# A change to a kernel

A Trainium2 kernel in raw Bass. Each change is traced through the code before it is run; then its result is given, and at the end why.

## The inputs

From the reference program:

~~~python
kernel_name = 'mk_gnn_preln_d4_gnn_r8_7ad552'
~~~

The reference program's inputs, by name, type and shape:

~~~text
x: float32 [12500, 48]
src: int32 [212500]
dst: int32 [212500]
edge_attr_40: float32 [212500, 40]
edge_weight: float32 [212500]
edge_weight1: float32 [212500, 1]
node_type_119: int32 [12500]
node_vec: float32 [12500]
L1_gnn_W1: float32 [48, 40]
L1_gnn_b1: float32 [48]
L1_gnn_W2: float32 [48, 48]
L1_gnn_b2: float32 [48]
L1_gnn_emb: float32 [119, 32]
L1_gnn_adaptW: float32 [32, 32]
L1_gnn_gamma: float32 [48]
L1_gnn_beta: float32 [48]
~~~

## The kernel

This version passes the check below. Parts that the changes do not touch are left out, as marked.

~~~python
import concourse.bass as bass
from concourse import mybir
from contextlib import ExitStack
N = 12500
C = 48
E = 212500
R = 40
NEL = 119
GE = 32
P = 128
NB_BITS = 7
NB = -(-N // P)
NPAD = NB * P
NBW = NB + 2
# ... lines 15 to 23 left out
GW = G * P
AHEAD = 3
DEPTH = GB
LEAD = DEPTH - 2
TI = T + LEAD * G
PARTS = 3
# ... lines 30 to 36 stand in the diff
CLEARED = NR // CLEARS
CLEARED_P = 66
CUTOFF = 6.0
LN_EPS = 1e-5
BIG = 2.0 ** 100
LAYERS = 2
# ... lines 43 to 45 left out
def gnn_kernel(nc, x, dst_cols, src_cols, dst_rows, src_rows, w_cols, logit_cols, logit_rows,
               attr_t, type_row, mult, w1_t, b1, w2e, emb, emb_t, adapt_t, gamma, beta, out):
# ... lines 48 to 53 left out
    X_AXIS = mybir.AxisListType.X
    ds = bass.ds
    with ExitStack() as ctx:
        def sb(name, shape, dt=f32):
            return ctx.enter_context(nc.sbuf_tensor(name, shape, dt))
        def sem(name):
            return ctx.enter_context(nc.semaphore(name))
# ... lines 61 to 63 left out
        table2 = dram("table2", (NPAD, CS))
        table3 = [dram(f"table3_{k}", (NPAD, C)) for k in range(LAYERS)]
        sums = [dram(f"sums{k}", (NR, CS)) for k in range(K)]
# ... lines 67 to 69 left out
        nodes = sb("nodes", [P, NB, C])
        h = sb("h", [P, NB, C])
        acc = sb("acc", [P, NBW, CS])
        table = sb("table", [P, NBW, PARTS, CT], bf16)
        embq = table[:, :, :, :].rearrange("p b k c -> p (b k c)")[:, 0:NBW * PARTS * GE].rearrange("p (b k c) -> p b k c", k=PARTS, c=GE)
        scratch = sb("scratch", [P, NB * CS + 16])
# ... lines 76 to 79 left out
        lg = sb("lg", [P, TI])
# ... lines 81 to 84 left out
        segmax = sb("segmax", [P, NBW])
        multc = sb("multc", [P, NB])
        gammab = sb("gammab", [P, C])
# ... lines 88 to 104 left out
        gate = sb("gate", [P, 2, G, CS])
        prod = sb("prod", [P, 2, G, CS])
        rest = sb("rest", [P, G, CS])
        parts = sb("parts", [P, 2, G, PARTS, CS], bf16)
        dup = sb("dup", [P, G])
        dmp = sb("dmp", [P, G])
# ... lines 111 to 116 stand in the diff
        junk = scratch[:, GW:2 * GW]
        def ps(name, shape):
            return ctx.enter_context(nc.psum_tensor(name, shape, f32))
        psum_acc = ctx.enter_context(nc.psum_tensor("psum_acc", [P, 2, 512], f32))
        psum_exp = [ps(f"psum_exp{r}", [P, 512]) for r in range(2)]
        psum_mlp = [ps(f"psum_mlp{r}", [P, 512]) for r in range(2)]
        psum_comb = [ps(f"psum_comb{r}", [P, 512]) for r in range(2)]
        zc = scratch[0:NEL, 0:ZR * ZB * P].bitcast(i32).rearrange("p (r n) -> p r n", r=ZR)
        zhot = scratch[0:NEL, ZR * ZB * P:(ZR + 2) * ZB * P].rearrange("p (r n) -> p r n", r=2)
# ... lines 126 to 129 left out
        stat = sb("stat", [P, 4, NB])
        tbl_flat = table[:, :, :, :].rearrange("p b k c -> p (b k c)").bitcast(f32)
        acc_flat = acc[:, :, :].rearrange("p b c -> p (b c)")
# ... lines 133 to 147 left out
        def layernorm_relu(link, nv, s_var, s_std, turn, src, dst, mul=None, room=None, made=None):
            squares = scratch[:, 0:NB * C].rearrange("p (b c) -> p b c", c=C) if room is None else room
# ... lines 150 to 155 left out
            for b in range(0, NB, step):
                link(nv.tensor_tensor(squares, dst[:, b:b + step, :], dst[:, b:b + step, :], ALU.mult))
                link(nv.tensor_reduce(out=v[:, b:b + step], in_=squares, axis=X_AXIS, op=ALU.add))
            nv.tensor_scalar(v, v, 1.0 / C, LN_EPS, ALU.mult, ALU.add).then_inc(s_var, 1)
            nv.wait_ge(s_std, turn + 1)
            link(nv.reciprocal(r, stat[:, 3, :]))
            if mul is None:
                for b in range(0, NB, NB // 2):
                    half = dst[:, b:b + NB // 2, :]
                    last = nv.scalar_tensor_tensor(out=half, in0=half, scalar=0.0,
                                                   in1=r[:, b:b + NB // 2].unsqueeze(2).to_broadcast([P, NB // 2, C]),
                                                   op0=ALU.max, op1=ALU.mult)
                    if made is None:
                        link(last)
                    else:
                        last.then_inc(made, 1)
# ... lines 172 to 177 stand in the diff
            link(nv.tensor_copy(to[:, :, 1, :], left))
            link(nv.tensor_tensor(to[:, :, 2, :], left, to[:, :, 1, :], ALU.subtract))
        def std(act, s_var, s_std, turn):
            act.wait_ge(s_var, turn + 1)
            nc.scalar.activation(stat[:, 3, :], stat[:, 1, :], ACT.Sqrt).then_inc(s_std, 1)
        def chain(eng, name):
            s, n = sem(name), [0]
            def link(instruction):
                n[0] += 1
                instruction.then_inc(s, 1)
                eng.wait_ge(s, n[0])
            return link
        def table_out(sp, s_made, s_landed, dram_table, src):
            half = src.shape[1] // 2
            for k in range(2):
                sp.wait_ge(s_made, k + 1)
                sp.dma_start(dram_table.rearrange("(p b) c -> p (b c)", p=P)[:, k * half:(k + 1) * half],
                             src[:, k * half:(k + 1) * half]).then_inc(s_landed, 16)
            sp.wait_ge(s_landed, 32)
        nv = nc.vector
# ... lines 198 to 204 left out
        s_var = sem("s_var"); s_std = sem("s_std")
# ... lines 206 to 208 left out
        with nc.Block() as block:
            @block.sync
            def _(sp):
                sp.dma_start(int_a, src_cols).then_inc(s_ints, 16)
                sp.dma_start(int_b, dst_cols).then_inc(s_ints, 16)
                sp.dma_start(dr_i, dst_rows.rearrange("(q j) e -> q (j e)", j=GS)).then_inc(s_rowints, 16)
                sp.dma_start(sr_i, src_rows.rearrange("(q j) e -> q (j e)", j=GS)).then_inc(s_rowints, 16)
                sp.dma_start(w[:, 0:T], w_cols).then_inc(s_w, 16)
                sp.dma_start(nodes[:, :, :].rearrange("p b c -> p (b c)"), x).then_inc(s_x, 16)
                sp.dma_start(lg[:, 0:T], logit_cols).then_inc(s_lg, 16)
                sp.wait_ge(s_srowd, 1)
                for k in range(2):
                    sp.dma_start(rows16_dram[k].rearrange("(q j) e -> q (j e)", j=GS), rows16[:, k, :]).then_inc(s_srowout, 16)
                sp.wait_ge(s_ranged, 1)
                sp.dma_start(ranges_dram, idx[0:QS, 0:2 * GS]).then_inc(s_rangeout, 16)
                sp.wait_ge(s_rangeout, 16)
                sp.dma_start(ranges[0:1, :], ranges_dram.rearrange("q j -> (q j)").unsqueeze(0)).then_inc(s_rangein, 16)
                sp.wait_ge(s_rangein, 16)
                sp.wait_ge(s_srowout, 32)
                sp.wait_ge(s_lg, 16)
            @block.gpsimd
            def _(pool):
                nc.gpsimd.iota(iota[:, :], pattern=[[1, NBW * P]], base=0, channel_multiplier=0).then_inc(s_consts, 1)
                nc.gpsimd.memset(lower[:, :], 1.0).then_inc(s_consts, 1)
                pool.wait_ge(s_consts, 2)
                nc.gpsimd.affine_select(out=lower[:, :], in_=lower[:, :], compare_op=ALU.is_gt, fill=0.0,
                                        base=0, pattern=[[-1, P]], channel_multiplier=1).then_inc(s_consts, 1)
            @block.scalar
            def _(act):
                act.dma_start(multc[:, :], mult).then_inc(s_small, 16)
                act.dma_start(gammab[:, :], gamma.partition_broadcast(P)).then_inc(s_small, 16)
                act.dma_start(betab[:, :], beta.partition_broadcast(P)).then_inc(s_small, 16)
                act.dma_start(w1s[:, :], w1_t).then_inc(s_small, 16)
                act.dma_start(b1s[:, :], b1).then_inc(s_small, 16)
                act.dma_start(w2s[:, :], w2e).then_inc(s_small, 16)
                act.dma_start(ea[:, 0:GE], emb).then_inc(s_small, 16)
                act.dma_start(embts[:, :], emb_t).then_inc(s_small, 16)
                act.dma_start(adapts[:, :], adapt_t).then_inc(s_small, 16)
                act.wait_ge(s_small, 9 * 16)
            @block.vector
            def _(dve):
# ... lines 250 to 267 left out
                nv.scalar_tensor_tensor(out=rows16[:, 1, :], in0=sr_i, scalar=float(NB),
                                        in1=tmp, op0=ALU.mult, op1=ALU.add).then_inc(s_srowd, 1)
# ... lines 270 to 279 left out
                nv.memset(stat[:, 3, 1:2], 0.0).then_inc(s_ranged, 1)
        with nc.Block() as block:
            @block.sync
            def _(sp):
                sp.wait_ge(s_zout, ZT)
                sp.dma_start(by_partition(table0, (C, C0)), embst).then_inc(s_embout, 16)
                for k in range(2):
                    sp.wait_ge(s_h0, k + 1)
                    sp.dma_start(by_partition(table0, (0, C))[:, k * NB // 2:(k + 1) * NB // 2, :],
                                 h[:, k * NB // 2:(k + 1) * NB // 2, :]).then_inc(s_table0, 16)
                sp.wait_ge(s_table0, 32)
                sp.wait_ge(s_embout, 16)
            @block.gpsimd
            def _(pool):
                nc.gpsimd.iota(int_a[:, 0:1], pattern=[[0, 1]], base=0, channel_multiplier=1).then_inc(s_consts, 1)
                nc.gpsimd.iota(int_a[:, 1:1 + NBW], pattern=[[P, NBW]], base=0, channel_multiplier=1).then_inc(s_consts, 1)
                nc.gpsimd.iota(int_a[:, 1 + NBW:2 + NBW], pattern=[[0, 1]], base=TRASH, channel_multiplier=1).then_inc(s_consts, 1)
                pool.wait_ge(s_typec, 1)
                for q in range(ZT):
                    pool.wait_ge(s_zin[q % ZR], 16 * (q // ZR + 1))
                    if q >= 2:
                        pool.wait_ge(s_zmm, q - 1)
                    nc.gpsimd.tensor_scalar(zhot[:, q % 2, :], zc[:, q % ZR, :], typec[0:NEL, 0:1], None,
                                            ALU.is_equal).then_inc(s_zhot, 1)
            @block.vector
            def _(dve):
# ... lines 306 to 326 left out
                nv.tensor_scalar(a, a, -PI / CUTOFF, PI / 2, ALU.mult, ALU.add).then_inc(s_sinin, 1)
# ... lines 328 to 335 left out
            def _(pe):
                nc.tensor.matmul(psum_mlp[0][0:NEL, 0:GE], embts[:, :], adapts[:, :], start=True, stop=True).then_inc(s_eamm, 1)
                pe.wait_ge(s_ea, 1)
                for q in range(ZT):
                    pe.wait_ge(s_zhot, q + 1)
                    if q >= 2:
                        pe.wait_ge(s_zout, q - 1)
                    for b in range(ZB):
                        last = nc.tensor.matmul(psum_exp[q % 2][:, b * 2 * GE:(b + 1) * 2 * GE],
                                                zhot[:, q % 2, b * P:(b + 1) * P], ea[:, :], start=True, stop=True)
                    last.then_inc(s_zmm, 1)
            @block.scalar
            def _(act):
                for q in range(min(ZR, ZT)):
                    act.dma_start(zc[:, q, :], type_row[0, q * ZB * P:(q + 1) * ZB * P].partition_broadcast(NEL)).then_inc(s_zin[q], 16)
                for q in range(ZT):
                    if q == ZT - 2:
                        act.wait_ge(s_sinin, 1)
                        nc.scalar.activation(cw[:, :], int_a.bitcast(f32), ACT.Sin).then_inc(s_sin, 1)
                    act.wait_ge(s_zmm, q + 1)
                    pv = psum_exp[q % 2][:, 0:ZB * 2 * GE].rearrange("p (b c) -> p b c", c=2 * GE)
                    nc.scalar.copy(embst[:, q * ZB:(q + 1) * ZB, :], pv[:, :, 0:GE])
                    nc.scalar.copy(embq32[:, q * ZB:(q + 1) * ZB, :], pv[:, :, GE:2 * GE]).then_inc(s_zout, 1)
                    if q == 5:
                        std(act, s_var, s_std, 0)
                    if q + ZR < ZT:
                        act.dma_start(zc[:, q % ZR, :], type_row[0, (q + ZR) * ZB * P:(q + ZR + 1) * ZB * P].partition_broadcast(NEL)).then_inc(s_zin[q % ZR], 16)
# ... lines 363 to 394 left out
        def first_pass(name, src_table, cols, weights):
# ... lines 396 to 406 left out
            with nc.Block() as block:
                @block.gpsimd
                def _(pool):
                    def gather(g, j):
                        pool.wait_ge(s_idx, g + 1)
                        pool.sem_inc(s_seen, 1)
                        for u in range(j % RING * G, (j % RING + 1) * G):
                            pool.indirect_dma_start(
                                out=rows[:, u, 0:width], out_offset=None, in_=src_table,
                                in_offset=bass.IndirectOffsetOnAxis(ap=idx[:, u:u + 1], axis=0)).then_inc(s_rows[j % RING], 16)
                    with pool.Fori(0, TURNS) as i:
                        for j in range(GB):
                            gather(i * GB + j, j)
                    gather(NG, NG)
                @block.sync
                def _(sp):
# ... lines 423 to 425 left out
                    def store_hidden(g, par):
                        sp.wait_ge(s_hid, g + 3)
                        sp.sem_inc(s_seen, 1)
                        sp.dma_start(hid_dram[:, ds(g * GW, GW)], hid[0:C, par, :]).then_inc(s_hidout[par], 16)
                    def load_pair(i, peeled):
                        for j in range(2):
                            sp.wait_ge(s_mlp1, i * 2 + (j + 1))
                            sp.sem_inc(s_seen, 1)
                            sp.dma_start(attr[j % 2], attr_t[:, ds((i * 2 + j) * GW, GW)]).then_inc(s_attr[j % 2], 16)
                            sp.wait_ge(s_free, i * 2 + (j + RING - 1))
                            sp.sem_inc(s_seen, 1)
                            sp.dma_start(drow[:, j % 2, :], rows16_dram[0, ds(i * 2 + j, 1), :].squeeze(0).partition_broadcast(P)).then_inc(s_bcast[j % 2], 16)
                            sp.dma_start(lrow[:, j % 2, :], logit_rows[ds(i * 2 + j, 1), :].squeeze(0).partition_broadcast(P)).then_inc(s_bcast[j % 2], 16)
# ... lines 439 to 452 left out
                    sp.wait_ge(s_cleared, K * CLEARS * 16)
                @block.scalar
                def _(act):
                    def stage(slot, column):
                        nc.scalar.copy(idx[:, slot * G:(slot + 1) * G], srow[:, ds(column, G)]).then_inc(s_idx, 1)
                    def part0(g, par):
                        act.wait_ge(s_prod32, g + 1)
                        act.sem_inc(s_seen, 1)
                        nc.scalar.copy(parts[:, par, :, 0, 0:cols], prod[:, par, :, 0:cols]).then_inc(s_part0, 1)
                    def part1(g, par):
                        act.wait_ge(s_rest, g + 1)
                        act.sem_inc(s_seen, 1)
                        nc.scalar.copy(parts[:, par, :, 1, 0:cols], rest[:, :, 0:cols]).then_inc(s_part1, 1)
# ... lines 466 to 480 left out
                    with act.Fori(0, TURNS) as i:
                        spans = load_ranges(act, i)
                        for j in range(GB):
                            act.wait_ge(s_bcast[j % 2], i * (16 * GB) + 32 * (j // 2 + 1))
                            act.sem_inc(s_seen, 1)
                            with act.Fori(*spans[j]) as k:
# ... lines 487 to 489 left out
                                nc.scalar.activation(pen[:, :], drow[:, j % 2, :], ACT.Abs, scale=BIG, bias=far[:, ds(k, 1)]).then_inc(s_pen, 1)
# ... lines 491 to 507 left out
                def _(dve):
                    nv.memset(clear, 0.0).then_inc(s_zero, 1)
                    nv.memset(acc_flat, 0.0).then_inc(s_clear, 1)
# ... lines 511 to 516 left out
                    def leave(g, par):
                        dve.wait_ge(s_part0, g + 1)
                        nv.tensor_tensor(rest[:, :, 0:cols], prod[:, par, :, 0:cols], parts[:, par, :, 0, 0:cols], ALU.subtract).then_inc(s_rest, 1)
                    def part2(g, par):
                        dve.wait_ge(s_part1, g + 1)
                        nv.tensor_tensor(parts[:, par, :, 2, 0:cols], rest[:, :, 0:cols], parts[:, par, :, 1, 0:cols], ALU.subtract).then_inc(s_part2, 1)
                    leave(0, 0)
                    with dve.Fori(0, TURNS) as i:
                        spans = load_ranges(dve, i)
                        for j in range(GB):
# ... lines 527 to 530 left out
                            with dve.Fori(*spans[j]) as k:
# ... lines 532 to 537 left out
                                nv.tensor_scalar(onet[:, :], drow[:, j % 2, :], node[:, ds(k, 1)], None, ALU.is_equal).then_inc(s_onet, 1)
# ... lines 539 to 541 left out
                                nv.tensor_tensor_reduce(out=junk, in0=lrow[:, j % 2, :], in1=pen[:, :], scale=1.0, scalar=-BIG,
                                                        op0=ALU.subtract, op1=ALU.max, accum_out=wmax[:, :]).then_inc(s_wmax, 1)
                                dve.wait_ge(s_added, win)
                                dve.wait_ge(s_mm, win)
                                nv.tensor_tensor(acc[:, ds(k, 1), 0:cols].rearrange("p b c -> p (b c)"), acc[:, ds(k, 1), 0:cols].rearrange("p b c -> p (b c)"),
                                                 psum_acc[:, 0, 0:cols], ALU.add).then_inc(s_added, 1)
# ... lines 548 to 560 left out
                def _(pe):
                    pe.sem_inc(s_mlp1, 2)
                    pe.reg_mov(wn_pe, 1)
                    with pe.Fori(0, TURNS) as i:
                        spans = load_ranges(pe, i)
                        for j in range(GB):
# ... lines 567 to 577 left out
                            with pe.Fori(*spans[j]) as k:
                                win = pe.snap(wn_pe)
                                pe.wait_ge(s_hot, win)
                                for u in range(G):
                                    for q in range(PARTS):
                                        last = nc.tensor.matmul(psum_acc[:, 0, 0:cols], onehot[:, u, :], parts[:, j % 2, u, q, 0:cols],
# ... lines 584 to 586 left out
                                for u in range(G):
                                    for q in range(PARTS):
                                        last = nc.tensor.matmul(psum_exp[j % 2][:, u * GE:(u + 1) * GE], onet[:, u * P:(u + 1) * P],
                                                                embq[:, ds(k, 1), q, :].rearrange("p b c -> p (b c)"),
                                                                start=False, stop=False)
                                last.then_inc(s_exp, 1)
# ... lines 593 to 599 stand in the diff
            s_weighed = sem(name + "_weighed")
            s_flushed = sem(name + "_flushed")
            arrived = order * TURNS * 16 * G
            with nc.Block() as block:
                @block.gpsimd
                def _(pool):
                    with pool.Fori(0, TURNS) as i:
                        for j in range(GB):
                            pool.wait_ge(s_idx, i * GB + (j + 1))
                            pool.sem_inc(s_seen, 1)
                            for u in range(j * G, (j + 1) * G):
                                pool.indirect_dma_start(
                                    out=ring[:, u, 0:cols], out_offset=None, in_=src_table,
                                    in_offset=bass.IndirectOffsetOnAxis(ap=idx[:, u:u + 1], axis=0)).then_inc(s_landed_rows[j], 16)
                @block.scalar
                def _(act):
                    def stage(slot, column):
                        nc.scalar.copy(idx[:, slot * G:(slot + 1) * G], srow[:, ds(column, G)]).then_inc(s_idx, 1)
                    for j in range(LEAD):
                        stage(j, j * G)
                    with act.Fori(0, TURNS) as i:
                        for j in range(GB):
                            act.wait_ge(s_done, i * GB + (j + 1))
                            act.sem_inc(s_seen, 1)
                            stage((j + LEAD) % DEPTH, i * U + (j + LEAD) * G)
                            act.wait_ge(s_landed_rows[j], i * (16 * G) + (arrived + 16 * G))
                            act.sem_inc(s_seen, 1)
                            for u in range(G):
                                last = nc.scalar.activation(ring[:, j * G + u, 0:cols], ring[:, j * G + u, 0:cols], ACT.Copy,
                                                            scale=weights[:, ds(i * U + (j * G + u), 1)])
# ... lines 630 to 635 stand in the diff
                    dve.sem_inc(s_done, 1)
                    if order == 0:
                        dve.sem_inc(s_kept, 1)
                        dve.reg_mov(wn_dve, 1)
# ... lines 640 to 646 stand in the diff
                                         psum_acc[:, ds((win + 1) & 1, 1), 0:cols].rearrange("p r c -> p (r c)"), ALU.add).then_inc(s_made, 1)
                    with dve.Fori(0, TURNS) as i:
                        spans = load_ranges(dve, i)
                        for j in range(GB):
                            dve.reg_mov(room_dve, dve.snap(wn_dve))
                            with dve.Fori(*spans[j]) as k:
# ... lines 653 to 655 left out
                                nv.tensor_tensor(hot[:, j % 2, :, :],
                                                 iota[:, ds(k * P, P)].unsqueeze(1).to_broadcast([P, G, P]),
                                                 dstf[:, ds(i * U + j * G, G)].unsqueeze(2).to_broadcast([P, G, P]),
# ... lines 659 to 666 left out
                def _(pe):
# ... lines 668 to 670 left out
                    with pe.Fori(0, TURNS) as i:
                        spans = load_ranges(pe, i)
                        for j in range(GB):
                            pe.wait_ge(s_weighed, i * GB + (j + 1))
                            pe.sem_inc(s_seen, 1)
                            with pe.Fori(*spans[j]) as k:
# ... lines 677 to 679 left out
                                pe.wait_ge(s_spread, win)
                                for u in range(G):
                                    last = nc.tensor.matmul(psum_acc[:, ds(win & 1, 1), 0:cols].rearrange("p r c -> p (r c)"),
                                                            hot[:, j % 2, u, :], ring[:, j * G + u, 0:cols],
                                                            start=(u == 0), stop=(u == G - 1))
# ... lines 685 to 708 stand in the diff
        s_onet1 = sem("l1_onet")
        s_closed1 = sem("l1_closed")
        s_exp1 = sem("l1_exp")
        s_mlp = sem("l1_mlp")
        s_gate = sem("l1_gate")
# ... lines 714 to 717 left out
        s_scat = [sem(f"l1_scat{c}") for c in range(K)]
# ... lines 719 to 721 left out
        with nc.Block() as block:
            @block.sync
            def _(sp):
                with sp.Fori(0, TURNS) as i:
                    for j in range(GB):
                        g = i * GB + j
                        sp.wait_ge(s_mlp, g + 1)
                        sp.sem_inc(s_seen, 1)
                        sp.dma_start(hid[0:C, j % 2, :], hid_dram[:, ds(g * GW, GW)]).then_inc(s_hidin[j % 2], 16)
                        sp.wait_ge(s_msg, g + 1)
                        sp.sem_inc(s_seen, 1)
                        sp.dma_start(drow[:, j % 2, :], rows16_dram[0, ds(g, 1), :].squeeze(0).partition_broadcast(P)).then_inc(s_in[j % 2], 16)
                        sp.dma_start(srcrow[:, j % 2, :], rows16_dram[1, ds(g, 1), :].squeeze(0).partition_broadcast(P)).then_inc(s_in[j % 2], 16)
                sp.wait_ge(s_mlp, NG + 1)
                sp.sem_inc(s_hidin[NG % 2], 16)
            @block.vector
            def _(dve):
# ... lines 739 to 741 left out
                def leave(g, par):
                    dve.wait_ge(s_p0, g + 1)
                    nv.tensor_tensor(rest[:, :, :], prod[:, par, :, :], parts[:, par, :, 0, :], ALU.subtract).then_inc(s_r, 1)
                def part2(g, par):
                    dve.wait_ge(s_p1, g + 1)
                    nv.tensor_tensor(parts[:, par, :, 2, :], rest[:, :, :], parts[:, par, :, 1, :], ALU.subtract).then_inc(s_p2, 1)
                def turn(i, peeled):
                    spans = load_ranges(dve, i)
                    for j in range(GB):
# ... lines 751 to 754 left out
                        with dve.Fori(*spans[j]) as k:
# ... lines 756 to 758 left out
                            nv.tensor_scalar(onet[:, :], drow[:, j % 2, :], node[:, ds(k, 1)], None, ALU.is_equal).then_inc(s_onet1, 1)
# ... lines 760 to 763 left out
                        for u in range(G):
                            nv.tensor_scalar(same[:, j % 2, u, :], srcrow[:, j % 2, u * P:(u + 1) * P],
                                             srow[:, ds(i * U + (j * G + u), 1)], None, ALU.is_equal).then_inc(s_same, 1)
# ... lines 767 to 770 left out
                        for u in range(G):
                            nv.tensor_tensor_reduce(out=onehot[:, u, 0:P], in0=same[:, j % 2, u, :], in1=lower[:, :], scale=1.0, scalar=0.0,
                                                    op0=ALU.mult, op1=ALU.max, accum_out=dup[:, u:u + 1]).then_inc(s_dup, 1)
# ... lines 774 to 776 left out
                        nv.scalar_tensor_tensor(out=dmp[:, :], in0=srow[:, ds(i * U + j * G, G)], scalar=trash[:, 0:1],
                                                in1=dup[:, :], op0=ALU.subtract, op1=ALU.mult).then_inc(s_dmp, 1)
# ... lines 779 to 783 left out
                        nv.tensor_tensor(prod[:, j % 2, :, :], gate[:, j % 2, :, :], ph[:, :, 0:CS], ALU.mult).then_inc(s_msg, 1)
                        dve.wait_ge(s_dmp, g + 1)
                        dve.wait_ge(s_landed, g + (RING - 1))
                        nv.tensor_tensor(idx[:, j % RING * G:(j % RING + 1) * G], srow[:, ds(i * U + j * G, G)], dmp[:, :],
                                         ALU.subtract).then_inc(s_idx1, 1)
# ... lines 789 to 794 left out
            def _(pe):
# ... lines 796 to 815 left out
                def turn(i, peeled):
# ... lines 817 to 842 left out
            def _(act):
                act.sem_inc(s_out, 2)
                act.sem_inc(s_gate, 2)
                def part0(g, par):
                    act.wait_ge(s_msg, g + 3)
                    act.sem_inc(s_seen, 1)
                    nc.scalar.copy(parts[:, par, :, 0, :], prod[:, par, :, :]).then_inc(s_p0, 1)
                def part1(g, par):
                    act.wait_ge(s_r, g + 1)
                    act.sem_inc(s_seen, 1)
                    nc.scalar.copy(parts[:, par, :, 1, :], rest[:, :, :]).then_inc(s_p1, 1)
                def hand_over(g, slot):
# ... lines 855 to 857 left out
                    nc.scalar.activation(rows[:, slot * G:(slot + 1) * G, 0:CS],
                                         psum_comb[slot % 2][:, 0:G * CS].rearrange("p (g c) -> p g c", c=CS), ACT.Copy).then_inc(s_out, 1)
                def turn(i, peeled):
# ... lines 861 to 882 left out
            def _(pool):
                pool.sem_inc(s_landed, RING)
                def turn(i, peeled):
                    for j in range(GB):
# ... lines 887 to 891 left out
                        for u in range(j * G, (j + 1) * G):
                            c, slot = u % K, u % (RING * G)
                            if u >= K or not peeled:
                                pool.wait_ge(s_scat[c], i * (16 * U // K) + 16 * (u // K))
                                pool.sem_inc(s_seen, 1)
                            pool.indirect_dma_start(out=sums[c], out_offset=bass.IndirectOffsetOnAxis(ap=idx[:, slot:slot + 1], axis=0),
                                                    in_=rows[:, slot, 0:CS], in_offset=None, compute_op=ALU.add).then_inc(s_scat[c], 16)
                        pool.sem_inc(s_landed, 1)
                turn(0, True)
                with pool.Fori(1, TURNS) as i:
# ... lines 902 to 949 stand in the diff
            def _(sp):
                table_out(sp, s_h3, s_h3out, table3[0], h_flat)
            @block.vector
            def _(dve):
                link = chain(dve, "s_epi2_chain")
# ... lines 955 to 998 stand in the diff
    import concourse.bacc as bacc
    from concourse.bass_utils import run_bass_kernel_spmd
    def padded(a, n, fill=0):
        a = np.asarray(a)
        return np.concatenate([a, np.full((n - a.shape[0],) + a.shape[1:], fill, a.dtype)])
    def node_major(a):
        a = padded(a, NPAD)
# ... lines 1006 to 1008 left out
    last = NPAD - 1
    s, d = padded(src, ne, last), padded(dst, ne, last)
# ... lines 1011 to 1032 left out
~~~

## The check

Each version is built for the chip and then run in the instruction-level simulator with its race detector on. The run must end, and the outputs must be finite and agree with the reference within bounds. A version can fail by a data race, a semaphore race, a deadlock, NaN or inf, wrong values, a read of memory that it has not written, or a refusal by the build. The simulator fills memory that was never written with NaN and refuses most reads of bytes that still belong to an earlier tile.

## Change 1, to the kernel above

~~~diff
--- before.py
+++ after.py
@@ -30,7 +30,7 @@
 C0 = C + GE
 CS = C + 1
 CT = C + 2
-K = 8
+K = 4
 TRASH = NPAD
 NR = NPAD + P
 CLEARS = 24
@@ -111,6 +111,7 @@
         wmax = sb("wmax", [P, 1])
         warm = sb("warm", [C, 1])
         far = sb("far", [P, NBW])
+        rstd = sb("rstd", [P, NB])
         dots = sb("dots", [P, G, GE])
         adaptg = sb("adaptg", [P, G])
         pen = scratch[:, 0:GW]
@@ -172,6 +173,25 @@
             else:
                 link(nv.tensor_tensor(dst, dst, bc(r), ALU.mult))
                 link(nv.tensor_tensor(dst, dst, mul.unsqueeze(1).to_broadcast([P, NB, C]), ALU.mult))
+        halves = [slice(0, NB // 2), slice(NB // 2, NB)]
+        def spread(a, b):
+            return a[:, b].unsqueeze(2).to_broadcast([P, NB // 2, C])
+        def centre(link, nv, s_centred, src, dst):
+            s = stat[:, 0, :]
+            for b in halves:
+                link(nv.tensor_reduce(out=s[:, b], in_=src[:, b, :], axis=X_AXIS, op=ALU.add))
+                link(nv.tensor_scalar(s[:, b], s[:, b], 1.0 / C, None, ALU.mult))
+                nv.tensor_tensor(dst[:, b, :], src[:, b, :], spread(s, b), ALU.subtract).then_inc(s_centred, 1)
+        def variance(link, nv, s_squared, s_var, turn, squares):
+            v = stat[:, 1, :]
+            for r, b in enumerate(halves):
+                nv.wait_ge(s_squared, 2 * turn + r + 1)
+                link(nv.tensor_reduce(out=v[:, b], in_=squares[:, b, :], axis=X_AXIS, op=ALU.add))
+            nv.tensor_scalar(v, v, 1.0 / C, LN_EPS, ALU.mult, ALU.add).then_inc(s_var, 1)
+        def square(act, s_centred, s_squared, turn, dst, squares):
+            for r, b in enumerate(halves):
+                act.wait_ge(s_centred, 2 * turn + r + 1)
+                nc.scalar.activation(squares[:, b, :], dst[:, b, :], ACT.Square).then_inc(s_squared, 1)
         def split(link, to, x, left):
             link(nv.tensor_copy(to[:, :, 0, :], x))
             link(nv.tensor_tensor(left, x, to[:, :, 0, :], ALU.subtract))
@@ -593,7 +613,7 @@
                                 pe.reg_add(wn_pe, wn_pe, 1)
                             nc.tensor.matmul(psum_exp[j % 2][:, 0:G * GE], zeros[0:1, 0:P], zeros[0:1, 0:G * GE],
                                              start=False, stop=True).then_inc(s_closed, 1)
-        def light_pass(order, name, src_table, cols, weights):
+        def light_pass(order, name, src_table, cols, weights, total, before=None):
             s_idx = sem(name + "_idx")
             s_done = sem(name + "_done")
             s_clear = sem(name + "_clear")
@@ -630,6 +650,8 @@
                             last.then_inc(s_weighed, 1)
                 @block.vector
                 def _(dve):
+                    if before is not None:
+                        before(dve)
                     nv.memset(acc_flat, 0.0).then_inc(s_clear, 1)
                     nv.memset(psum_acc[:, :, 0:CS], 0.0).then_inc(s_clear, 1)
                     dve.wait_ge(s_clear, 2)
@@ -640,7 +662,7 @@
                     dve.reg_mov(before_dve, NB)
                     def keep(win, s_made):
                         k = dve.snap(before_dve, min_val=0, max_val=NB)
-                        block_acc = acc[:, ds(k, 1), 0:cols].rearrange("p b c -> p (b c)")
+                        block_acc = total[:, ds(k, 1), 0:cols].rearrange("p b c -> p (b c)")
                         dve.wait_ge(s_kept, win)
                         dve.wait_ge(s_picked, win + 1)
                         nv.tensor_tensor(block_acc, block_acc,
@@ -685,24 +707,45 @@
                                 last.then_inc(s_picked, 1)
                                 pe.reg_add(wn_pe, wn_pe, 1)
         first_pass("l0", table0, C, w)
-        s_var1 = sem("s_var1"); s_std1 = sem("s_std1")
+        s_var1 = sem("s_var1"); s_std1 = sem("s_std1"); s_centred1 = sem("s_centred1"); s_squared1 = sem("s_squared1")
+        s_hm = sem("s_hm"); s_high = sem("s_high"); s_left = sem("s_left"); s_middle = sem("s_middle")
+        hm = scratch[:, 0:NB * C].rearrange("p (b c) -> p b c", c=C)
+        left1 = acc[:, 0:NB, 0:C]
         with nc.Block() as block:
             @block.vector
             def _(dve):
                 link = chain(dve, "s_epi0_chain")
+                for b in halves:
+                    link(nv.tensor_tensor(nodes[:, b, :], nodes[:, b, :], acc[:, b, 0:C], ALU.add))
+                centre(link, nv, s_centred1, nodes[:, :, :], h[:, :, :])
+                variance(link, nv, s_squared1, s_var1, 0, hm)
+                link(nv.memset(table[:, NB:NBW, :, :], 0.0))
                 link(nv.tensor_tensor(adapt[:, G:], adapt[:, G:], cw[:, :], ALU.mult))
-                link(nv.memset(table[:, NB:NBW, :, :], 0.0))
-                link(nv.tensor_tensor(nodes[:, :, :], nodes[:, :, :], acc[:, 0:NB, 0:C], ALU.add))
-                layernorm_relu(link, nv, s_var1, s_std1, 0, nodes[:, :, :], h[:, :, :])
-                hm = scratch[:, 0:NB * C].rearrange("p (b c) -> p b c", c=C)
-                link(nv.tensor_tensor(hm, h[:, :, :], multc[:, :].unsqueeze(2).to_broadcast([P, NB, C]), ALU.mult))
-                left = acc[:, 0:NB, 0:C]
-                split(link, table[:, 0:NB, :, 0:C], hm, left)
-                split(link, table[:, 0:NB, :, C:C + 1], multc[:, :].unsqueeze(2), left[:, :, 0:1])
-                split(link, table[:, 0:NB, :, C + 1:CT], segmax[:, 0:NB].unsqueeze(2), left[:, :, 0:1])
+                dve.wait_ge(s_std1, 1)
+                link(nv.reciprocal(rstd[:, :], stat[:, 3, :]))
+                link(nv.tensor_tensor(stat[:, 2, :], rstd[:, :], multc[:, :], ALU.mult))
+                for b in halves:
+                    nv.scalar_tensor_tensor(out=hm[:, b, :], in0=h[:, b, :], scalar=0.0, in1=spread(stat[:, 2, :], b),
+                                            op0=ALU.max, op1=ALU.mult).then_inc(s_hm, 1)
+                for r, b in enumerate(halves):
+                    dve.wait_ge(s_high, r + 1)
+                    nv.tensor_tensor(left1[:, b, :], hm[:, b, :], table[:, b, 0, 0:C], ALU.subtract).then_inc(s_left, 1)
+                small = stat[:, 0, :].unsqueeze(2)
+                split(link, table[:, 0:NB, :, C:C + 1], multc[:, :].unsqueeze(2), small)
+                split(link, table[:, 0:NB, :, C + 1:CT], segmax[:, 0:NB].unsqueeze(2), small)
+                for r, b in enumerate(halves):
+                    dve.wait_ge(s_middle, r + 1)
+                    link(nv.tensor_tensor(table[:, b, 2, 0:C], left1[:, b, :], table[:, b, 1, 0:C], ALU.subtract))
             @block.scalar
             def _(act):
+                square(act, s_centred1, s_squared1, 0, h[:, :, :], hm)
                 std(act, s_var1, s_std1, 0)
+                for r, b in enumerate(halves):
+                    act.wait_ge(s_hm, r + 1)
+                    nc.scalar.copy(table[:, b, 0, 0:C], hm[:, b, :]).then_inc(s_high, 1)
+                for r, b in enumerate(halves):
+                    act.wait_ge(s_left, r + 1)
+                    nc.scalar.copy(table[:, b, 1, 0:C], left1[:, b, :]).then_inc(s_middle, 1)
         s_in = [sem(f"l1_in{r}") for r in range(2)]
         s_hidin = [sem(f"l1_hidin{r}") for r in range(2)]
         s_same = sem("l1_same"); s_dup = sem("l1_dup"); s_dmp = sem("l1_dmp"); s_idx1 = sem("l1_idx")
@@ -902,48 +945,74 @@
                     turn(i, False)
                 for c in range(K):
                     pool.wait_ge(s_scat[c], 16 * T // K)
-        s_var2 = sem("s_var2"); s_std2 = sem("s_std2"); s_exped = sem("s_exped")
-        s_sum = [sem(f"s_sum{r}") for r in range(3)]
+        s_var2 = sem("s_var2"); s_std2 = sem("s_std2"); s_centred2 = sem("s_centred2"); s_squared2 = sem("s_squared2")
+        s_exped = sem("s_exped")
+        s_sum = [[sem(f"s_sum{c}_{r}") for c in range(K)] for r in range(2)]
         s_used = sem("s_used"); s_t2 = sem("s_t2"); s_t2out = sem("s_t2out")
         n49 = NB * CS
-        copies = [tbl_flat[:, 0:n49], scratch[:, 0:n49]]
+        half49 = n49 // 2
         flat_acc = acc_flat[:, 0:n49]
+        def copy_room(c, r):
+            if c == 3:
+                return tbl_flat[:, n49:n49 + half49] if r == 0 else tbl_flat[:, 0:half49]
+            return (acc_flat, tbl_flat, scratch)[c][:, r * half49:(r + 1) * half49]
         t2 = tbl_flat[:, 0:n49].rearrange("p (b c) -> p b c", c=CS)
+        sq2 = scratch[:, 0:NB * C].rearrange("p (b c) -> p b c", c=C)
+        agg = acc[:, 0:NB, 0:C]
         with nc.Block() as block:
             @block.sync
             def _(sp):
-                sp.dma_start(flat_acc, sums[0][0:NPAD, :].rearrange("(p b) c -> p (b c)", p=P)).then_inc(s_sum[2], 16)
-                for c in range(1, K):
-                    if c >= 3:
-                        sp.wait_ge(s_used, c - 2)
-                    sp.dma_start(copies[c % 2], sums[c][0:NPAD, :].rearrange("(p b) c -> p (b c)", p=P)).then_inc(s_sum[c % 2], 16)
+                for r in range(2):
+                    for c in range(K):
+                        if c == 3 and r == 1:
+                            sp.wait_ge(s_used, 1)
+                        sp.dma_start(copy_room(c, r), sums[c][0:NPAD, :].rearrange("(p b) c -> p (b c)", p=P)[:, r * half49:(r + 1) * half49]).then_inc(s_sum[r][c], 16)
                 table_out(sp, s_t2, s_t2out, table2, tbl_flat[:, 0:n49])
             @block.vector
             def _(dve):
                 link = chain(dve, "s_epi1_chain")
+                for b in halves:
+                    link(nv.scalar_tensor_tensor(out=h[:, b, :], in0=h[:, b, :], scalar=0.0, in1=spread(rstd, b), op0=ALU.max, op1=ALU.mult))
                 link(nv.tensor_tensor(nodes[:, :, :], nodes[:, :, :], betab[:, :].unsqueeze(1).to_broadcast([P, NB, C]), ALU.add))
-                dve.wait_ge(s_sum[2], 16)
-                for c in range(1, K):
-                    dve.wait_ge(s_sum[c % 2], 16 * ((c + 1) // 2))
-                    nv.tensor_tensor(flat_acc, flat_acc, copies[c % 2], ALU.add).then_inc(s_used, 1)
-                    dve.wait_ge(s_used, c)
-                tot = stat[:, 0, :]
-                link(nv.tensor_scalar(tot, acc[:, 0:NB, C], 1e-8, None, ALU.max))
-                link(nv.reciprocal(stat[:, 1, :], tot))
-                link(nv.tensor_tensor(acc[:, 0:NB, 0:C], acc[:, 0:NB, 0:C], stat[:, 1, :].unsqueeze(2).to_broadcast([P, NB, C]), ALU.mult))
-                link(nv.tensor_tensor(h[:, :, :], h[:, :, :], acc[:, 0:NB, 0:C], ALU.add))
+                for r, b in enumerate(halves):
+                    part = flat_acc[:, r * half49:(r + 1) * half49]
+                    dve.wait_ge(s_sum[r][0], 16)
+                    for c in range(1, K):
+                        dve.wait_ge(s_sum[r][c], 16)
+                        nv.tensor_tensor(part, part, copy_room(c, r), ALU.add).then_inc(s_used, 1)
+                        dve.wait_ge(s_used, r * (K - 1) + c)
+                    tot = stat[:, 0, b]
+                    link(nv.tensor_scalar(tot, acc[:, b, C], 1e-8, None, ALU.max))
+                    link(nv.reciprocal(stat[:, 1, b], tot))
+                    link(nv.tensor_tensor(agg[:, b, :], agg[:, b, :], spread(stat[:, 1, :], b), ALU.mult))
+                    link(nv.tensor_tensor(h[:, b, :], h[:, b, :], agg[:, b, :], ALU.add))
+                centre(link, nv, s_centred2, h[:, :, :], agg)
+                variance(link, nv, s_squared2, s_var2, 0, sq2)
                 link(nv.memset(t2[:, :, C:CS], 1.0))
-                layernorm_relu(link, nv, s_var2, s_std2, 0, h[:, :, :], acc[:, 0:NB, 0:C], gammab[:, :])
-                link(nv.tensor_tensor(nodes[:, :, :], nodes[:, :, :], acc[:, 0:NB, 0:C], ALU.add))
-                layernorm_relu(link, nv, s_var2, s_std2, 1, nodes[:, :, :], t2[:, :, 0:C], made=s_t2)
+                dve.wait_ge(s_std2, 1)
+                link(nv.reciprocal(stat[:, 2, :], stat[:, 3, :]))
+                for b in halves:
+                    link(nv.tensor_tensor(agg[:, b, :], agg[:, b, :], spread(stat[:, 2, :], b), ALU.mult))
+                    link(nv.tensor_tensor(agg[:, b, :], agg[:, b, :], gammab[:, :].unsqueeze(1).to_broadcast([P, NB // 2, C]), ALU.mult))
+                    link(nv.tensor_tensor(nodes[:, b, :], nodes[:, b, :], agg[:, b, :], ALU.add))
+                centre(link, nv, s_centred2, nodes[:, :, :], t2[:, :, 0:C])
+                variance(link, nv, s_squared2, s_var2, 1, sq2)
+                dve.wait_ge(s_std2, 2)
+                link(nv.reciprocal(stat[:, 2, :], stat[:, 3, :]))
+                for b in halves:
+                    nv.scalar_tensor_tensor(out=t2[:, b, 0:C], in0=t2[:, b, 0:C], scalar=0.0, in1=spread(stat[:, 2, :], b),
+                                            op0=ALU.max, op1=ALU.mult).then_inc(s_t2, 1)
             @block.scalar
             def _(act):
+                nc.scalar.activation(lg[:, :], lg[:, :], ACT.Exp).then_inc(s_exped, 1)
+                square(act, s_centred2, s_squared2, 0, agg, sq2)
                 std(act, s_var2, s_std2, 0)
+                square(act, s_centred2, s_squared2, 1, t2[:, :, 0:C], sq2)
                 std(act, s_var2, s_std2, 1)
-                nc.scalar.activation(lg[:, :], lg[:, :], ACT.Exp).then_inc(s_exped, 1)
-        light_pass(0, "l2", table2, CS, lg)
-        s_var3 = sem("s_var3"); s_std3 = sem("s_std3"); s_neg = sem("s_neg"); s_elu = sem("s_elu")
-        s_h3 = sem("s_h3"); s_h3out = sem("s_h3out")
+                act.wait_ge(s_exped, 1)
+        light_pass(0, "l2", table2, CS, lg, acc)
+        s_var3 = sem("s_var3"); s_std3 = sem("s_std3"); s_centred3 = sem("s_centred3"); s_squared3 = sem("s_squared3")
+        s_neg = sem("s_neg"); s_elu = sem("s_elu"); s_h3 = sem("s_h3"); s_h3out = sem("s_h3out")
         e3 = scratch[:, 0:NB * C].rearrange("p (b c) -> p b c", c=C)
         with nc.Block() as block:
             @block.sync
@@ -955,44 +1024,55 @@
                 a3 = acc[:, 0:NB, 0:C]
                 link(nv.tensor_scalar(stat[:, 0, :], acc[:, 0:NB, C], 1e-30, None, ALU.max))
                 link(nv.reciprocal(stat[:, 1, :], stat[:, 0, :]))
-                link(nv.tensor_tensor(a3, a3, stat[:, 1, :].unsqueeze(2).to_broadcast([P, NB, C]), ALU.mult))
-                nv.tensor_scalar(e3, a3, 0.0, None, ALU.min).then_inc(s_neg, 1)
-                link(nv.tensor_scalar(a3, a3, 0.0, -1.0, ALU.max, ALU.add))
-                link(nv.tensor_tensor(nodes[:, :, :], nodes[:, :, :], a3, ALU.add))
-                dve.wait_ge(s_elu, 1)
-                link(nv.tensor_tensor(nodes[:, :, :], nodes[:, :, :], e3, ALU.add))
-                layernorm_relu(link, nv, s_var3, s_std3, 0, nodes[:, :, :], h[:, :, :], made=s_h3)
+                for b in halves:
+                    link(nv.tensor_tensor(a3[:, b, :], a3[:, b, :], spread(stat[:, 1, :], b), ALU.mult))
+                    nv.tensor_scalar(e3[:, b, :], a3[:, b, :], 0.0, None, ALU.min).then_inc(s_neg, 1)
+                for b in halves:
+                    link(nv.scalar_tensor_tensor(out=nodes[:, b, :], in0=a3[:, b, :], scalar=0.0, in1=nodes[:, b, :], op0=ALU.max, op1=ALU.add))
+                for r, b in enumerate(halves):
+                    dve.wait_ge(s_elu, r + 1)
+                    link(nv.scalar_tensor_tensor(out=nodes[:, b, :], in0=e3[:, b, :], scalar=-1.0, in1=nodes[:, b, :], op0=ALU.add, op1=ALU.add))
+                centre(link, nv, s_centred3, nodes[:, :, :], h[:, :, :])
+                variance(link, nv, s_squared3, s_var3, 0, e3)
+                dve.wait_ge(s_std3, 1)
+                link(nv.reciprocal(stat[:, 2, :], stat[:, 3, :]))
+                for b in halves:
+                    nv.scalar_tensor_tensor(out=h[:, b, :], in0=h[:, b, :], scalar=0.0, in1=spread(stat[:, 2, :], b),
+                                            op0=ALU.max, op1=ALU.mult).then_inc(s_h3, 1)
             @block.scalar
             def _(act):
-                act.wait_ge(s_neg, 1)
-                nc.scalar.activation(scratch[:, 0:NB * C], scratch[:, 0:NB * C], ACT.Exp).then_inc(s_elu, 1)
+                for r, b in enumerate(halves):
+                    act.wait_ge(s_neg, r + 1)
+                    nc.scalar.activation(e3[:, b, :], e3[:, b, :], ACT.Exp).then_inc(s_elu, 1)
+                square(act, s_centred3, s_squared3, 0, h[:, :, :], e3)
                 std(act, s_var3, s_std3, 0)
-        light_pass(1, "l3a", table3[0], C, w)
-        s_y1 = sem("s_y1"); s_y1out = sem("s_y1out")
         third = 1.0 / (LAYERS + 1)
+        y1 = acc_flat[:, 0:NBW * C].rearrange("p (b c) -> p b c", c=C)
+        light_pass(1, "l3a", table3[0], C, w, y1)
+        s_y1out = sem("s_y1out")
         with nc.Block() as block:
             @block.sync
             def _(sp):
-                table_out(sp, s_y1, s_y1out, table3[1], scratch[:, 0:NB * C])
-            @block.vector
-            def _(dve):
-                link = chain(dve, "s_epi3_chain")
-                for b in range(0, NB, NB // 2):
-                    nv.tensor_copy(e3[:, b:b + NB // 2, :], acc[:, b:b + NB // 2, 0:C]).then_inc(s_y1, 1)
-                link(nv.tensor_tensor(h[:, :, :], h[:, :, :], acc[:, 0:NB, 0:C], ALU.add))
-                link(nv.scalar_tensor_tensor(out=nodes[:, :, :], in0=h[:, :, :], scalar=third, in1=nodes[:, :, :], op0=ALU.mult, op1=ALU.add))
-        light_pass(2, "l3b", table3[1], C, w)
+                sp.dma_start(table3[1].rearrange("(p b) c -> p (b c)", p=P), acc_flat[:, 0:NB * C]).then_inc(s_y1out, 16)
+                sp.wait_ge(s_y1out, 16)
+        def average(dve):
+            link = chain(dve, "s_epi3_chain")
+            link(nv.tensor_tensor(h[:, :, :], h[:, :, :], y1[:, 0:NB, :], ALU.add))
+            link(nv.scalar_tensor_tensor(out=nodes[:, :, :], in0=h[:, :, :], scalar=third, in1=nodes[:, :, :], op0=ALU.mult, op1=ALU.add))
+        light_pass(2, "l3b", table3[1], C, w, y1, average)
         s_res = sem("s_res"); s_resout = sem("s_resout")
         with nc.Block() as block:
             @block.vector
             def _(dve):
-                nv.scalar_tensor_tensor(out=nodes[:, :, :], in0=acc[:, 0:NB, 0:C], scalar=third, in1=nodes[:, :, :],
-                                        op0=ALU.mult, op1=ALU.add).then_inc(s_res, 1)
+                for b in halves:
+                    nv.scalar_tensor_tensor(out=nodes[:, b, :], in0=y1[:, b, :], scalar=third, in1=nodes[:, b, :],
+                                            op0=ALU.mult, op1=ALU.add).then_inc(s_res, 1)
             @block.sync
             def _(sp):
-                sp.wait_ge(s_res, 1)
-                sp.dma_start(out, nodes[:, :, :].rearrange("p b c -> p (b c)")).then_inc(s_resout, 16)
-                sp.wait_ge(s_resout, 16)
+                for r in range(2):
+                    sp.wait_ge(s_res, r + 1)
+                    sp.dma_start(out[:, r * NB // 2 * C:(r + 1) * NB // 2 * C], nodes[:, halves[r], :].rearrange("p b c -> p (b c)")).then_inc(s_resout, 16)
+                sp.wait_ge(s_resout, 32)
 def kernel(x, src, dst, edge_attr_40, edge_weight, edge_weight1, node_type_119, node_vec, L1_gnn_W1, L1_gnn_b1,
            L1_gnn_W2, L1_gnn_b2, L1_gnn_emb, L1_gnn_adaptW, L1_gnn_gamma, L1_gnn_beta):
     import numpy as np
~~~

### Trace

**Step 1, the diff in order.**
- `K = 8` becomes 4: the number of `sums`, `s_scat` and clearing DMAs.
- `rstd` [P, NB] is added to SBUF, 392 bytes per partition.
- Helpers `halves`, `spread`, `centre`, `variance`, `square` are added; they touch `stat` rows 0 and 1, a destination, squares and two semaphores.
- `light_pass` gains `total` and `before`; `keep` adds into `total`.
- The block after `first_pass` is rebuilt: `hm`, `left1`, `table`, `rstd`, and `s_hm`, `s_high`, `s_left`, `s_middle`.
- The sums block loads in halves through `copy_room`, with `s_sum[r][c]` and `s_used`; Exp of `lg` moves first.
- The ELU block is halved.
- `y1` becomes a packed view of `acc_flat`; `average` runs inside pass l3b.
- The output leaves in two DMAs.

**Step 2, K = 4.** NB = 98, NPAD = 12544 and NR = 12672, so one clear is 528 rows. The scatter uses `c = u % K` and waits for `i * (16 * U // K) + 16 * (u // K)`. In the peeled turn u = 4 waits for 16 on `s_scat[0]`, the increment of u = 0; u = 7 waits for 16 on `s_scat[3]`. For i = 1, u = 0 waits for 16·U/4, every earlier scatter of that copy. Could `pool.sem_inc(s_landed, 1)` now free a slot too early? Each issue waits for the scatter K back, and 4 back is a stricter bound than 8. The clear count, `K * CLEARS * 16`, scales. The clearing loop is among the left-out lines, so its shape is not judged.

**Step 3, the helpers.** `centre` ends each half with `.then_inc(s_centred, 1)` and no wait on the same engine. The Trainium skill says VectorE needs a semaphore for a same-engine read after write. Is `dst` read by VectorE too soon? `variance` waits `s_squared >= 2 * turn + r + 1`; ScalarE raises that only after waiting `s_centred >= 2 * turn + r + 1`. For turn 0 the values are 1 and 2, for turn 1 they are 3 and 4. Once both halves of `variance` are through, both writes of `dst` and the reads of `stat[:, 0]` have completed. The second half's `s[:, b]` occupies other columns, so it does not disturb the first subtraction.

**Step 4, the block after first_pass.** `nodes` is updated by linked adds, `h` becomes the centred value, and ScalarE puts squares in `hm`. The write of `hm` by `scalar_tensor_tensor` comes after the linked reductions that read those squares. `rstd` is written by a linked reciprocal before `stat[:, 2]` takes `rstd * multc`, also linked. `max(h,0) * r * mult` equals the old product.

`left1[:, b]` reads `hm` and `table[:, b, 0]` after `s_high >= r + 1`, and ScalarE raised that after `s_hm >= r + 1`. The last subtraction waits `s_middle`, raised after `s_left`. Could `split` collide with ScalarE's copies? ScalarE writes part 0 or 1, columns 0:C; `split` writes columns C and C+1. They are different 2-byte elements. `small` is `stat[:, 0, :]`, whose last reader finished in step 3; its shape [P, 98, 1] matches. `left1` lies in `acc`, whose reads were linked.

**Step 5, loading the sums.** CS = 49, so n49 = 4802 and half49 = 2401. `tbl_flat` has 100·3·50/2 = 7500 floats. Copy 1 takes 0:4802, and copy 3 of r = 0 takes 4802:7203, inside 7500. Copy 3 of r = 1 takes 0:2401, which held copy 1 of r = 0. Is that reuse ordered? `sp.wait_ge(s_used, 1)` passes after the first add, the one that read copy 1 of r = 0.

`s_used` runs 1, 2, 3 and then 4, 5, 6; the waits `r * (K - 1) + c` name the same values. Each DMA has its own semaphore reaching 16, so no two loads share a count. Half r = 1 begins at 2401 = 49·49, exactly row 49 of `acc`, so `acc[:, b, C]` and `agg[:, b, :]` belong to the loaded half.

**Step 6, the rest of that block.** `h` must first become the normalised value, as `nodes` and `table` did not keep it: `max(h,0) * rstd` does so, with `rstd` written in step 4. That `rstd` is a separate tile matters, because `stat[:, 2]` is reused. `sq2` overwrites `scratch`, copy 2, only after `s_centred2`, which follows all six adds. `t2` overwrites `tbl_flat` after the same adds.

Turn 1 writes `sq2` at `s_centred2 >= 3`; the turn 0 reductions were linked before that increment. `stat[:, 3]` is rewritten by the second Sqrt after `s_var2 = 2`, past the linked reciprocal. `table_out` sends 2401 columns per `s_t2`; the column of ones was a linked memset earlier. Exp of `lg` is closed by `act.wait_ge(s_exped, 1)`.

**Step 7, the ELU block.** `e3[:, b]` gets the minimum and raises `s_neg`; ScalarE exponentiates and raises `s_elu`. VectorE adds `max(a3,0)` and then `e3 - 1`, the same sum as before. The squares overwrite `e3` after linked reads. `h` halves of 49·48 = 2352 match `table_out`'s half, and `s_h3` reaches 2.

**Step 8, y1 and light_pass.** `y1` has 100 rows of 48, 4800 of `acc_flat`'s 4900 floats. `memset(acc_flat)` zeroes them, and the initial `before_dve = NB` points at row 98, beyond the 98 rows sent. The DMA copies `acc_flat[:, 0:4704]`, which is rows 0 to 97 of each partition, as `table3[1]` wants.

In l3b, does the memset destroy `y1` before `average` reads it? `before(dve)` stands above the memset, and both its instructions are linked with waits. The store's read is closed by `sp.wait_ge(s_y1out, 16)` before the block ends. The final `keep` call in l3a is in left-out lines; the new DMA stands in the next block. In the printed l2 sequence, `tensor_scalar(stat[:, 0, :], acc...)` likewise reads that result first thing in the next block.

**Step 9, output and legality.** For r = 0 and 1 the column bounds are 0:2352 and 2352:4704; `s_res` reaches 2 and `s_resout` 32. New operands are SBUF only, starting at partition 0, and `nc.scalar` uses Square, Exp and copies, all within ScalarE's abilities. Semaphores grow by about ten net (five for `s_sum`, six for centring and squaring, four for the table, minus four `s_scat` and one `s_y1`). The full total cannot be formed from the printed lines.

**Step 10, weighing.** No fault followed from the changed lines. The riskiest new access is copy 3 of r = 1 landing on `tbl_flat[:, 0:2401]`, closed by `sp.wait_ge(s_used, 1)`. Next is the in-place reuse of `acc_flat` by `average` and the memset, closed by the links. Residual doubt lies in unseen clearing lines and the end of the light pass. The forecast is a pass.

Verdict before the run: it passes the check (chance of passing: 84 in 100).

### Result

The version passed the check. It also gave the right result on a Trainium2 chip.

## Why change 1 passed

A near version failed with a semaphore race:

~~~text
SemaphoreRace: DVE (I-6441) waits for semaphore $212 s_sum0 >= 16, which can be met by SP (I-6418) (incremented it to 16) and also by SP (I-6422) (incremented it to 32): on hardware the wait may pass after either.
~~~

From that version to this one:

~~~diff
--- before.py
+++ after.py
@@ -948,5 +948,5 @@
         s_var2 = sem("s_var2"); s_std2 = sem("s_std2"); s_centred2 = sem("s_centred2"); s_squared2 = sem("s_squared2")
         s_exped = sem("s_exped")
-        s_sum = [sem(f"s_sum{c}") for c in range(K)]
+        s_sum = [[sem(f"s_sum{c}_{r}") for c in range(K)] for r in range(2)]
         s_used = sem("s_used"); s_t2 = sem("s_t2"); s_t2out = sem("s_t2out")
         n49 = NB * CS
@@ -967,5 +967,5 @@
                         if c == 3 and r == 1:
                             sp.wait_ge(s_used, 1)
-                        sp.dma_start(copy_room(c, r), sums[c][0:NPAD, :].rearrange("(p b) c -> p (b c)", p=P)[:, r * half49:(r + 1) * half49]).then_inc(s_sum[c], 16)
+                        sp.dma_start(copy_room(c, r), sums[c][0:NPAD, :].rearrange("(p b) c -> p (b c)", p=P)[:, r * half49:(r + 1) * half49]).then_inc(s_sum[r][c], 16)
                 table_out(sp, s_t2, s_t2out, table2, tbl_flat[:, 0:n49])
             @block.vector
@@ -977,7 +977,7 @@
                 for r, b in enumerate(halves):
                     part = flat_acc[:, r * half49:(r + 1) * half49]
-                    dve.wait_ge(s_sum[0], 16 * (r + 1))
+                    dve.wait_ge(s_sum[r][0], 16)
                     for c in range(1, K):
-                        dve.wait_ge(s_sum[c], 16 * (r + 1))
+                        dve.wait_ge(s_sum[r][c], 16)
                         nv.tensor_tensor(part, part, copy_room(c, r), ALU.add).then_inc(s_used, 1)
                         dve.wait_ge(s_used, r * (K - 1) + c)
~~~

The easiest place to break is the loading of `sums` in halves. SP issues copies 0 to 3 of the first half and copies 0 to 2 of the second with no wait; only `if c == 3 and r == 1: sp.wait_ge(s_used, 1)` holds one back. Both loads of a copy can therefore be in flight together.

The near version gave both the one semaphore `s_sum[c]`. Its message says DVE's wait for `s_sum0 >= 16` can be met by SP (I-6418) or SP (I-6422), which raise it to 16 and to 32. By the code these are likely the first-half and second-half loads of copy 0.

The Trainium skill gives the chip's reason: up to 16 engines each add 1 as they finish, so a later DMA's early completions can fill an earlier one's count. DVE could then add half-landed data. That harm was not run on a chip.

Here `s_sum[r][c]` gives each of the eight loads its own semaphore, and `dve.wait_ge(s_sum[r][c], 16)` can be met only by the full completion of the load it names. The `s_used` wait separately orders the reuse of `tbl_flat[:, 0:half49]`.

The trace in hindsight. The forecast was right. Step 5 decided it: "Each DMA has its own semaphore reaching 16, so no two loads share a count" is the fact the near version lacked. Step 10 ranked the reuse of `tbl_flat[:, 0:2401]` as riskiest; that reuse is closed as stated, but the near version broke at the load semaphores. Step 1 miscounts the helpers' semaphores: they touch three, `s_centred`, `s_squared` and `s_var`, not two; nothing in the later steps rests on that count. Recounted: 2·4 semaphores in `s_sum` against 3 before; 4802 + 2401 = 7203 of 7500 floats; 100·48 = 4800 of 4900.

Step 2 left the clearing loop, step 8 the final `keep` wait, and step 9 the semaphore total open on left-out lines. The pass settles that the build accepts the kernel and that the checker finds no race there; the chip's result was right too.

To carry over. When a load is split into parts whose DMAs can be in flight together and a wait is for one part alone, check that each part has its own semaphore: a wait for 16 on a shared one can be met by increments of the other part.
